# Attention layer followed by a top-2 routed eight-expert feed-forward

A Trainium2 kernel in raw Bass, and a series of changes to it. Each change is traced through the code, then its result is given.

The kernel runs 16 sequences of 512 rows as 64 attention units, each unit being one group of four heads, and each period of the main loop has eight steps. TensorE, ScalarE, VectorE, Pool and the sync queue each run their own program, ordered only by semaphores. Projections, scores and other small products pass through three PSUM banks in the order of `ring_at`: TensorE counts a filled bank in `s_ring_ready` and ScalarE counts an emptied one in `s_ring_done`. Projected queries and keys land in `full`, are split into three bf16 planes in `qk_parts` (by VectorE for sequence 0 and by Pool for the others), and go through DRAM to the score operands. The inputs `xT_sb` are double-buffered per sequence, and rows sent to experts are worked through in tiles after the attention loop.

## The inputs

The reference program's inputs, by name, type and shape:

~~~text
L0_attn_x: float32 [16, 512, 128]
L0_attn_Wq: float32 [128, 128]
L0_attn_bq: float32 [128]
L0_attn_Wk: float32 [128, 128]
L0_attn_bk: float32 [128]
L0_attn_Wv: float32 [128, 128]
L0_attn_bv: float32 [128]
L0_attn_Wo: float32 [128, 128]
L0_attn_bo: float32 [128]
L0_ffn_gate_w: float32 [8, 128]
L0_ffn_w1: float32 [8, 512, 128]
L0_ffn_w2: float32 [8, 128, 512]
L0_ffn_w3: float32 [8, 512, 128]
~~~

## The kernel

This version passes the check below. Parts that the changes do not touch are left out, as marked.

~~~python
from contextlib import ExitStack
import numpy as np
import concourse.bass as bass
from concourse import mybir
P = 128
NB, L, D = 16, 512, 128
NH = 16
DK = D // NH
NT = NB * L
QC = L // P
HG = 4
NG = NH // HG
VW = 32
PARTS = 3
KR = PARTS * PARTS * DK
KPLANES = 2 * PARTS
MB = 3
MR = 2
E, F = 8, 512
FC = F // P
HALVES = 2
TK = HALVES * P
REGION = NT + TK
FULL = 2 * NT // TK - (E - 1)
TILES = FULL + (2 * NT - FULL * TK) // P + E - 1
ROUTED = NB - 3
FIRST = 2 * ROUTED * L // TK - (E - 1)
ROW = 132
SKIP = 1 << 20
IDLE = 24
WARMING = (16, 96)
EPS = 1e-5
JITTER2 = 0.02
SCALE = float(1.0 / np.sqrt(np.float32(DK)))
BIG = 3.0e38
def layer(nc, xT, x, wqT, wkT, wvT, woT, bq, bk, bv, bo, gateT, w1T, w3T, w2T, out):
    f32, bf16, i32 = mybir.dt.float32, mybir.dt.bfloat16, mybir.dt.int32
    ALU, ACT, AXX = mybir.AluOpType, mybir.ActivationFunctionType, mybir.AxisListType.X
    q_parts_d = nc.dram_tensor("q_parts_d", [2, PARTS, DK, NH * L], bf16).ap()
    k_parts_d = nc.dram_tensor("k_parts_d", [2, KPLANES, DK, NH * L], bf16).ap()
    y_d = nc.dram_tensor("y_d", [2 * NT, D], f32).ap()
    rows_d = nc.dram_tensor("rows_d", [E * REGION + E * TK, ROW], f32).ap()
# ... lines 43 to 46 left out
    with ctx:
        def sb(name, shape, dt=f32):
            return ctx.enter_context(nc.sbuf_tensor(name + "_sb", shape, dt))
        def sem(name):
            return ctx.enter_context(nc.semaphore(name))
        regions = [sb(f"region{n}", [P, E * F]) for n in range(4)]
        QS = [regions[n][:, :].bitcast(bf16).rearrange("p (h q) -> p h q", h=NH) for n in (0, 1)]
        KS = [regions[n][:, :].bitcast(bf16).rearrange("p (h q) -> p h q", h=NH) for n in (2, 3)]
        W1, W3, W2 = regions[0], regions[2], regions[1]
        pt_flat = [sb(f"probs{n}", [P, HG * QC * L]) for n in range(2)]
        PT = [t[:, :].rearrange("p (j c q) -> p j c q", j=HG, c=QC) for t in pt_flat]
# ... lines 58 to 72 left out
        QM, KM = ([t[:, n, :] for n in range(MB)] for t in maxima_sb)
        full = [sb(f"full_{n}", [P, L]) for n in "qk"]
        qk_parts = [sb(f"{n}_parts", [P, PARTS, L], bf16) for n in "qk"]
        VE = [sb(f"values{n}", [P, QC, NH, VW]) for n in range(2)]
# ... lines 77 to 81 left out
        TN = sb("TN", [P, NG, L // VW, VW])
# ... lines 83 to 91 left out
        LL = sb("logits", [P, 2, QC, E])
# ... lines 93 to 97 left out
        H = sb("H", [P, 2, QC, E])
# ... lines 99 to 110 left out
        XE = [sb(f"sent{n}", [P, QC, 2, ROW]) for n in range(2)]
# ... lines 112 to 116 left out
        def table(words):
            first = table_at[0]
            table_at[0] += words
            return table_words[:, first:table_at[0]]
# ... lines 121 to 125 left out
        def psum(name, banks):
            return ctx.enter_context(nc.psum_tensor(name, [P, banks, L], f32))
# ... lines 128 to 130 left out
        def carve(n, at, words):
            return pt_flat[n][:, at:at + words]
        RING, YRING = 6, 3
        values_flat = VE[0][:, :, :, :].rearrange("p c h v -> p (c h v)")
        XG = [values_flat[:, n * HALVES * ROW:(n + 1) * HALVES * ROW].rearrange("p (w r) -> p w r", w=HALVES)
              for n in range(RING)]
        parts_flat = [t[:, :, :].rearrange("p t q -> p (t q)").bitcast(f32) for t in qk_parts]
        XGT = [parts_flat[1][:, n * TK:(n + 1) * TK] for n in range(2)]
        XB = [QM[0].bitcast(f32), QM[1].bitcast(f32),
              values_flat[:, RING * HALVES * ROW:RING * HALVES * ROW + TK], parts_flat[1][:, 2 * TK:3 * TK]]
        BRING = len(XB)
        at = 0
        SG = [carve(0, at + n * FC * TK, FC * TK).rearrange("p (c q) -> p c q", c=FC) for n in range(2)]
        at += 2 * FC * TK
        HH = [carve(0, at + n * FC * TK, FC * TK).rearrange("p (c q) -> p c q", c=FC) for n in range(2)]
        at += 2 * FC * TK
        YO = [carve(0, at + n * TK, TK).rearrange("p (w d) -> p w d", w=HALVES) for n in range(YRING)]
# ... lines 148 to 150 left out
        def tile_by_expert(first, last):
            words = (last - first) * E
            return [parts_flat[0][0:1, n * words:(n + 1) * words].rearrange("p (t e) -> p t e", e=E) for n in range(2)]
        FRING, RRING, FSTATS = 8, 7, 4
        def carve3(n):
            return carve(1, n * L, L).rearrange("p (c d) -> p c d", c=QC)
        Y0, Y1 = ([carve3(FRING * k + n) for n in range(FRING)] for k in range(2))
        RES = [regions[3][:, n * L:(n + 1) * L].rearrange("p (c d) -> p c d", c=QC) for n in range(RRING)]
        def statistics(at, words):
            first = RRING * L + FSTATS * QC * at
            return regions[3][:, first:first + FSTATS * QC * words]
        f_stats = statistics(0, 6).rearrange("p (n c w) -> p n c w", n=FSTATS, w=6)
        f_meanvar = statistics(6, 2).rearrange("p (n c w) -> p n c w", n=FSTATS, w=2)
        f_vareps, f_negmean, f_rstd, f_shift = (statistics(8 + n, 1).rearrange("p (n c) -> p n c", n=FSTATS)
                                                for n in range(4))
        sum_ps = [mx_ps[:, n, :] for n in range(4)] + [t[:, 0, :] for t in ring_ps]
        SUMS_HELD = len(sum_ps)
        s_weights_qk, s_weights_qk_last = sem("weights_qk"), 16 * 2
        s_biases_qk = sem("biases_qk")
        s_weights, s_weights_last = sem("weights"), 16 * 8
        s_const, s_woh = sem("constants"), sem("halved_wo")
        s_pre, s_logits, s_mags = sem("gate_sum_step"), sem("logits_done"), sem("magnitudes_done")
        s_ones = sem("rows_of_ones")
        s_pool_const, s_warm = sem("pool_constant"), sem("functions_loaded")
        s_xT, s_x = [sem(f"xT_loaded{n}") for n in range(2)], sem("x_loaded")
# ... lines 176 to 207 left out
        UNITS, STEPS = NB * NG, 2 * QC
        PERIODS = range(-2, NB * NG)
        def is_unit(u):
            return 0 <= u < UNITS
        def is_seq(b):
            return 0 <= b < NB
        BEHIND = {(0, 3): ("k1", 2), (1, 3): ("v0", 1), (1, 5): ("v1", 1), (1, 7): ("px", -2),
                  (2, 5): ("wo0", -1), (2, 7): ("wo1", -1), (3, 3): ("q0", 3), (3, 5): ("q1", 3), (3, 7): ("k0", 3)}
        BEFORE = (("q0", 0), ("q1", 0), ("k0", 0), ("k1", 0))
        ONCE = {(-2, 1): ("gc", 0), (-2, 2): ("gw", 0), (-2, 3): ("v0", 0), (-2, 4): ("v1", 0), (-2, 5): ("q0", 1),
                (-2, 6): ("q1", 1), (-2, 7): ("k0", 1), (-1, 0): ("k1", 1)}
        ROUTE = {(0, 0): range(0, 3), (0, 2): range(3, 6), (0, 4): range(6, 9), (1, 0): range(9, 10), (1, 4): range(10, 13),
                 (2, 0): range(13, 16), (2, 4): range(16, 19), (3, 0): range(19, 20)}
        ring_at, ring_count = {}, 0
        for what in BEFORE:
            ring_at[what] = ring_count
            ring_count += 1
# ... lines 225 to 241 left out
        TAIL_RING = {(1, 1): ("px", NB - 2), (5, 0): ("wo0", NB - 1), (5, 1): ("wo1", NB - 1),
                     (15, 1): ("px", NB - 1)}
        TAIL = ring_count
        for what in TAIL_RING.values():
            ring_at[what] = ring_count
            ring_count += 1
        def half(name):
            return slice(L // 2 * int(name[1]), L // 2 * (int(name[1]) + 1))
        def bank_of(n):
            return ring_ps[n % 3 if n < TAIL else 2][:, 0, :]
        def qk_loaded(u):
            return s_qk_loaded[u % (2 * NG)], UNIT_LOADS * (u // (2 * NG) + 1)
        def maxima_in(u):
            return s_maxima_in[u % MB], MAXIMA_LOADS * (u // MB + 1)
        def stored(b, which):
            return s_parts_stored[which], STORES[which] * (b + 1)
        def first_stored(which):
            return s_first_stored[which], 16 * (which + 1)
        def score_rows(t, g):
            return t[0:KR, HG * g:HG * (g + 1), :]
        def score_queries(b, g):
            return q_parts_d[b % 2, :, :, HG * g * L:HG * (g + 1) * L].rearrange("t d q -> (t d) q")\
                .unsqueeze(1).to_broadcast([PARTS * DK, PARTS, HG * L])
        def score_keys(b, g):
            first = k_parts_d[b % 2, 1:1 + PARTS, :, HG * g * L:HG * (g + 1) * L]
            return bass.AP(first.tensor, first.offset, [[NH * L, PARTS * DK], [DK * NH * L, PARTS], [1, HG * L]])
        def maxima_rows(t, u, r):
            return t[u % MB][r:P:2, :]
        def maxima_queries(u):
            b, g = divmod(u, NG)
            first = q_parts_d[b % 2, 0:2, :, HG * g * L:HG * (g + 1) * L]
            return bass.AP(first.tensor, first.offset, [[L, HG], [NH * L, 2 * DK], [1, L]])
        def maxima_keys(u, r):
            b, g = divmod(u, NG)
            first = k_parts_d[b % 2, r:r + 2, :, HG * g * L:HG * (g + 1) * L]
            return bass.AP(first.tensor, first.offset, [[L, HG], [NH * L, 2 * DK], [1, L]])
        def split_no(b, which):
            return 2 * (b - 1) + which
        def split_done(b, which):
            return (s_first_split, 8 - which) if b == 0 else (s_split, split_no(b, which) + 1)
        def halves(t):
            return HALVES if t < FULL else 1
        def rows_in(t):
            return s_xg[t % RING], 16 * (t // RING + 1)
        def blocks_in(t):
            return s_xb_in[t % BRING], 16 * (P // VW) * (t // BRING + 1)
        def blocks(t):
            return XB[t % BRING][:, 0:P * halves(t)]
        def rows_out(t):
            return s_y_out[t % YRING], 16 * sum(halves(n) for n in range(t % YRING, t + 1, YRING))
        def is_tile(t):
            return 0 <= t < TILES
        SPARE, SENT = 16, 16 * 2 * QC
        NORM, LN, RT, SENT_STEPS, OFFS = 8, 2 * QC, 20, QC + 3, QC + 1
        block = ctx.enter_context(nc.Block())
        @block.sync
        def _(sp):
            def load_xT(b):
                if is_seq(b - 2):
                    sp.wait_ge(s_ring_ready, ring_at["v1", b - 2] + 1)
                sp.dma_start(xT_sb[b % 2][:, :], xT[:, b * L:(b + 1) * L]).then_inc(s_xT[b % 2], 16)
            load_xT(0)
            sp.dma_start(wk_sb[:, :], wkT).then_inc(s_weights_qk, 16)
            load_xT(1)
            for dst, src in ((wvg_sb[:, 0:D], wvT), (gate_sb[:, :], gateT)):
                sp.dma_start(dst, src).then_inc(s_weights, 16)
            for j in range(HG):
                sp.dma_start(wo_sb[VW * j:VW * (j + 1), :],
                             woT.rearrange("(g j d) n -> j g d n", j=HG, d=DK)[j]).then_inc(s_weights, 16)
            sp.dma_start(bv_sb[:, :], bv.to_broadcast([P, D])).then_inc(s_weights, 16)
            sp.dma_start(bo_sb[:, :], bo.to_broadcast([P, D])).then_inc(s_weights, 16)
            def by_head(planes):
                return planes.rearrange("t d (h q) -> (d h) t q", q=L)
            def load_x(b):
                if is_seq(b - 1):
                    sp.wait_ge(s_ysum, b)
                sp.dma_start(x_sb[:, :, :], x_b[b]).then_inc(s_x, 16)
            def store_parts(b, which):
# ... lines 320 to 323 left out
                if which == 0:
                    sp.dma_start(by_head(q_parts_d[b % 2]), qk_parts[0][:, :, :]).then_inc(s_parts_stored[0], 16)
                else:
                    for n, (i, j) in enumerate(((0, 1), (0, 2), (1, 0))):
                        parts = qk_parts[1][:, i:j + 1:j - i, :] if i < j else qk_parts[1][:, i::-1, :]
                        sp.dma_start(by_head(k_parts_d[b % 2, 2 * n:2 * n + 2]), parts).then_inc(s_parts_stored[1], 16)
            def load_maxima(u):
                b, g = divmod(u, NG)
                if g == 0:
                    for which in range(2):
                        sp.wait_ge(*(stored(b, which) if b > 0 else first_stored(which)))
                if u >= MB:
                    sp.wait_ge(s_mx_ready, QC * (u - MB + 1))
                s_loaded = maxima_in(u)[0]
                for r in range(2):
                    if u > 0:
                        sp.dma_start(maxima_rows(QM, u, r), maxima_queries(u)).then_inc(s_loaded, 16)
                    sp.dma_start(maxima_rows(KM, u, r), maxima_keys(u, r)).then_inc(s_loaded, 16)
            def load_qk(u):
# ... lines 343 to 346 left out
                if is_unit(u - 2 * NG):
                    sp.wait_ge(s_ring_ready, ring_at["st", u - 2 * NG, 15] + 1)
                else:
                    sp.wait_ge(s_ones, b % 2 + 1)
# ... lines 351 to 360 left out
            def load_weights(u, s_loaded, *weights):
                sp.wait_ge(s_ring_ready, ring_at["st", u, 15] + 1)
                words = slice(E * F // NG * (u % NG), E * F // NG * (u % NG + 1))
                for dst, src in weights:
                    sp.dma_start(dst[:, words], src[:, words]).then_inc(s_loaded, 16)
            sp.wait_ge(s_first_split, 3)
            sp.dma_start(by_head(q_parts_d[0, 0:2]), qk_parts[0][:, 0:2, :]).then_inc(s_first_stored[0], 16)
            sp.wait_ge(s_first_split, 4)
            sp.dma_start(by_head(k_parts_d[0, 2:3]), qk_parts[1][:, 0:1, :]).then_inc(s_first_stored[1], 16)
            sp.wait_ge(s_first_split, 6)
            sp.dma_start(by_head(k_parts_d[0, 0:2]), qk_parts[1][:, 0:2, :]).then_inc(s_first_stored[1], 16)
            load_maxima(0)
            load_maxima(1)
            sp.wait_ge(*split_done(0, 1))
            for plane in (3, 4, 5):
                sp.dma_start(by_head(k_parts_d[0, plane:plane + 1]), qk_parts[1][:, 5 - plane:6 - plane, :])\
                  .then_inc(s_parts_stored[1], 16)
            sp.wait_ge(*split_done(0, 0))
            sp.dma_start(by_head(q_parts_d[0, 2:3]), qk_parts[0][:, 2:3, :]).then_inc(s_parts_stored[0], 16)
            load_maxima(2)
            for u in (0, 1):
# ... lines 382 to 407 left out
            def pad_end(e):
                sp.wait_ge(s_ends, 1)
                end = sp.value_load(end_i[0:1, e:e + 1], min_val=0, max_val=E * REGION - TK)
                sp.dma_start(rows_d[bass.ds(end, P), :], padrow[:, :]).then_inc(s_pad, 16)
# ... lines 412 to 416 left out
            def first_row(t):
                return sp.value_load(row0_i[0:1, t:t + 1], min_val=0, max_val=E * REGION + (E - 1) * TK)
# ... lines 419 to 455 left out
            def final_store(b):
                sp.wait_ge(s_f_norm, b + 1)
                sp.dma_start(out_f[b], RES[b % RRING]).then_inc(s_f_stored[b % RRING], 16)
# ... lines 459 to 468 left out
        def _(pe):
            def ring_bank(*what):
                n = ring_at[what]
                if n >= 3:
                    pe.wait_ge(s_ring_done, n - 2 if n < TAIL else n)
                return bank_of(n)
            def maxima(u, c):
                n = QC * u + c
                if n >= 1:
                    pe.wait_ge(s_mx_done, n)
                if c == 0:
                    pe.wait_ge(*maxima_in(u))
                q, k = QM[u % MB], KM[u % MB]
                for j in range(HG):
                    rows = slice(VW * j, VW * (j + 1))
                    last = nc.tensor.matmul(mx_ps[:, j, :], q[rows, P * c:P * (c + 1)], k[rows, :], start=True, stop=True)
                last.then_inc(s_mx_ready, 1)
            def scores(u, i):
                b, g = divmod(u, NG)
                h, c = HG * g + i // QC, i % QC
                bank = ring_bank("st", u, i)
                if i == 0:
                    pe.wait_ge(*qk_loaded(u))
                    pe.wait_ge(s_m_loaded[u % 2], 16 * MR * (u // 2 + 1))
                nc.tensor.matmul(bank, KS[b % 2][0:KR + MR, h, P * c:P * (c + 1)],
                                 QS[b % 2][0:KR + MR, h, :], start=True, stop=True).then_inc(s_ring_ready, 1)
            def values(u, c):
                b, g = divmod(u, NG)
                if c == 0:
                    if u > 0:
                        pe.wait_ge(s_acc_drained, u)
                    pe.wait_ge(s_v_step, 3 * (b + 1))
                pe.wait_ge(s_ring_done, ring_at["st", u, (HG - 1) * QC + c] + 1)
                for j in range(HG):
                    last = nc.tensor.matmul(acc_ps[VW * j:VW * (j + 1), 0, :], VE[b % 2][:, c, HG * g + j, :],
                                            PT[u % 2][:, j, c, :], start=(c == 0), stop=(c == QC - 1))
                if c == QC - 1:
                    last.then_inc(s_pv_ready, 1)
            def negmax_to_rows(u):
                bank = ring_bank("mT", u)
                pe.wait_ge(s_mx_done, QC * (u + 1))
                nc.tensor.transpose(bank[0:HG * QC, 0:P], rowmax[u % 2][:, :], ident[:, :])\
                  .then_inc(s_ring_ready, 1)
            def behind(name, b):
                bank = ring_bank(name, b)
                if name in ("q0", "q1", "k0", "k1"):
                    if name == "q0":
                        pe.wait_ge(s_xT[b % 2], 16 * (b // 2 + 1))
                        if b == 0:
                            pe.wait_ge(s_weights_qk, s_weights_qk_last)
                    last = nc.tensor.matmul(bank[:, 0:L // 2], (wq_sb if name[0] == "q" else wk_sb)[:, :],
                                            xT_sb[b % 2][:, half(name)], start=True, stop=True)
                elif name == "gc":
                    pe.wait_ge(s_weights, s_weights_last)
                    pe.wait_ge(s_const, 1)
                    pe.wait_ge(s_woh, 1)
                    nc.tensor.matmul(bank[:, 0:E], centre[:, :], gate_sb[:, :], start=True, stop=True)
                    nc.tensor.transpose(bank[:, P:2 * P], wog_sb[:, 0:D], ident[:, :])
                    last = nc.tensor.transpose(bank[:, 2 * P:3 * P], bo_sb[:, :], ident[:, :])
                elif name == "gw":
                    pe.wait_ge(s_ring_done, ring_at["gc", b] + 1)
                    for n in range(2):
                        last = nc.tensor.matmul(bank[:, E * n:E * (n + 1)], ysum[:, n, :], wvg_sb[:, D:D + E],
                                                start=True, stop=True)
                elif name in ("v0", "v1"):
                    for i in range(QC // 2):
                        c = QC // 2 * int(name[1:]) + i
                        last = nc.tensor.matmul(bank[:, (D + E) * i:(D + E) * (i + 1)], xT_sb[b % 2][:, P * c:P * (c + 1)],
                                                wvg_sb[:, :], start=True, stop=True)
                elif name in ("wo0", "wo1"):
                    pe.wait_ge(s_at, b + 1)
                    if b == 0:
                        pe.wait_ge(s_ring_done, ring_at["gw", 0] + 1)
                    for i in range(QC // 2):
                        c = QC // 2 * int(name[2:]) + i
                        last = nc.tensor.matmul(bank[:, (D + E) * i:(D + E) * (i + 1)], attnT[:, P * c:P * (c + 1)],
                                                wog_sb[:, :], start=True, stop=True)
                elif name == "px":
                    pe.wait_ge(s_rt, RT * b + 12)
                    nc.tensor.matmul(bank[:, 0:QC * E], upper[:, :], Hs[:, :, :], start=True, stop=True)
                    last = nc.tensor.matmul(bank[:, QC * E:2 * QC * E], ones[:, :], Hs[:, :, :],
                                            start=True, stop=True)
                last.then_inc(s_ring_ready, 1)
# ... lines 552 to 559 left out
            for p in PERIODS:
                b, g = divmod(p, NG)
                for k in range(STEPS):
                    c = k // 2
                    if k % 2 == 0 and is_unit(p + 2):
                        maxima(p + 2, c)
                        if p + 2 in (0, 1):
                            for n in range(8):
                                nc.tensor.matmul(acc_ps[:, 0, :], QM[p + 2][:, 0:P], KM[p + 2][:, :], start=True, stop=True)
                    if is_unit(p):
                        scores(p, 2 * k)
                    if k % 2 == 1 and is_unit(p - 1):
                        values(p - 1, c)
                    if p == 0:
# ... lines 574 to 606 left out
            def tile_down(t):
                if t == 0:
                    pe.wait_ge(s_tab_done, 1)
                    pe.wait_ge(s_ring_done, TAIL)
                if t == FIRST:
                    pe.wait_ge(s_tab_done, 3)
# ... lines 613 to 649 left out
                    last = nc.tensor.matmul(sum_ps[b % SUMS_HELD], ident[:, :], part[b % FRING].rearrange("p c d -> p (c d)"),
                                            start=(n == 0), stop=(n == 1))
                last.then_inc(s_f_sum, 1)
        @block.scalar
        def _(act):
            nc.scalar.dma_start(wq_sb[:, :], wqT).then_inc(s_weights_qk, 16)
            for dst, src in ((bq_sb, bq), (bk_sb, bk)):
                nc.scalar.dma_start(dst[:, :], src).then_inc(s_biases_qk, 16)
            act.wait_ge(s_pool_const, 1)
            nc.scalar.activation(warm[:, :], ones[:, 0:1], ACT.Identity).then_inc(s_warm, 1)
            act.wait_ge(s_biases_qk, 16 * 2)
            def ring_bank(*what):
                act.wait_ge(s_ring_ready, ring_at[what] + 1)
                return bank_of(ring_at[what])
            def exp_chunk(u, i):
                if i == 0 and u >= 2:
                    act.wait_ge(s_pv_ready, u - 1)
                nc.scalar.activation(PT[u % 2][:, i // QC, i % QC, :], ring_bank("st", u, i),
                                     ACT.Exp, scale=SCALE).then_inc(s_ring_done, 1)
            def negmax_rows(u):
                if u >= 2:
                    act.wait_ge(s_m_split, u - 1)
                nc.scalar.activation(negmax[u % 2][:, :], ring_bank("mT", u)[0:HG * QC, 0:P], ACT.Copy)\
                  .then_inc(s_ring_done, 1)
            def behind(name, b):
                if name == "gc":
                    act.wait_ge(s_weights, s_weights_last)
                    nc.scalar.activation(wog_sb[:, 0:D], wo_sb[:, :], ACT.Copy, scale=0.5).then_inc(s_woh, 1)
                bank = ring_bank(name, b)
                if name in ("q0", "q1", "k0", "k1"):
                    which = int(name[0] == "k")
                    if b > 0:
                        act.wait_ge(*split_done(b - 1, which))
                    done = nc.scalar.activation(full[which][:, half(name)], bank[:, 0:L // 2], ACT.Identity,
                                                bias=(bq_sb, bk_sb)[which][:, 0:1])
                elif name == "gc":
                    nc.scalar.activation(wvg_sb[:, D:D + E], bank[:, 0:E], ACT.Copy)
                    done = nc.scalar.activation(ysum[:, 0:2, :], bank[:, P:3 * P].rearrange("p (n d) -> p n d", n=2), ACT.Copy)
                elif name == "gw":
                    nc.scalar.activation(wog_sb[:, D:D + E], bank[:, 0:E], ACT.Copy)
                    done = nc.scalar.activation(bog_sb[:, :], bank[:, E:2 * E], ACT.Copy)
                elif name in ("v0", "v1"):
                    chunks = slice(QC // 2 * int(name[1:]), QC // 2 * (int(name[1:]) + 1))
                    if b < 2:
                        act.wait_ge(s_cleared, b + 1)
                    if b >= 2:
                        act.wait_ge(s_pv_ready, NG * (b - 1))
                    if b >= 3:
                        act.wait_ge(s_pre, 2 * (b - 2))
                    rows = bank[:, 0:QC // 2 * (D + E)].rearrange("p (c d) -> p c d", c=QC // 2)
                    nc.scalar.activation(xgate[b % 3][:, chunks, :], rows[:, :, D:D + E], ACT.Copy)
                    done = nc.scalar.activation(VE[b % 2][:, chunks, :, DK:2 * DK],
                                                rows[:, :, 0:D].rearrange("p c (h d) -> p c h d", h=NH), ACT.Copy)
                elif name in ("wo0", "wo1"):
                    chunks = slice(QC // 2 * int(name[2:]), QC // 2 * (int(name[2:]) + 1))
                    if b > 0:
                        act.wait_ge(s_ysum, b)
                        act.wait_ge(s_pre, 2 * b)
                    done = nc.scalar.activation(attn_out[:, chunks, :], bank[:, 0:QC // 2 * (D + E)]
                                                .rearrange("p (c d) -> p c d", c=QC // 2), ACT.Copy)
                elif name == "px":
                    done = nc.scalar.activation(prefix[:, :, :, :], bank[:, 0:2 * QC * E]
                                                .rearrange("p (s c e) -> p s c e", s=2, c=QC), ACT.Copy)
                done.then_inc(s_ring_done, 1)
            def magnitudes(b):
                act.wait_ge(s_logits, b + 1)
                if b > 0:
                    act.wait_ge(s_rt, RT * b)
                nc.scalar.activation(mags[:, :, :], LL[:, 0, :, :], ACT.Abs).then_inc(s_mags, 1)
            def routing_exp(b):
                act.wait_ge(s_rt, RT * b + 8)
                nc.scalar.activation(expd[:, :, :, :], dist[:, :, :, :], ACT.Exp, scale=-1.0).then_inc(s_expd, 1)
            def normed_rows(b, c):
                if c == 0:
                    act.wait_ge(s_rstd, 4 * (b + 1))
                nc.scalar.activation(XE[b % 2][:, c, 0, 0:D], ysum[:, c, :], ACT.Identity, scale=rstd[:, c:c + 1],
                                     bias=shift[:, c:c + 1]).then_inc(s_sent_step, 1)
            def copy_weights(t):
                if t >= 2:
                    act.wait_ge(s_lin, 2 * (t - 1))
                if t == FIRST:
                    act.wait_ge(s_tab_done, 3)
                expert = act.value_load(woff_i[0:1, t:t + 1], min_val=0, max_val=(E - 1) * F)
                for to, held in ((W1T, W1), (W3T, W3)):
                    nc.scalar.activation(to[t % 2], held[:, bass.ds(expert, F)], ACT.Copy, scale=2.0)\
                      .then_inc(s_w_copied, 1)
            for what in BEFORE:
                behind(*what)
            act.wait_ge(*first_stored(0))
            for r in range(2):
                nc.scalar.dma_start(maxima_rows(QM, 0, r), maxima_queries(0)).then_inc(maxima_in(0)[0], 16)
            for p in PERIODS:
                b, g = divmod(p, NG)
                for k in range(STEPS):
                    if is_unit(p):
# ... lines 745 to 760 left out
                    if (p, k) == (UNITS - 1, 5):
                        act.wait_ge(s_tab_done, 1)
                        act.wait_ge(s_w13, 16 * 2 * NG)
                        act.wait_ge(*split_done(NB - 1, 1))
                        copy_weights(0)
            for t in range(TILES):
                if is_tile(t + 1):
                    copy_weights(t + 1)
                if t == 0:
                    magnitudes(NB - 2)
                    routing_exp(NB - 2)
                act.wait_ge(s_up, t + 1)
                if t == 0:
                    act.wait_ge(s_pv_ready, UNITS - 1)
                n = P * halves(t)
                nc.scalar.activation(SG[t % 2][:, :, 0:n], up_ps[:, :, 0:n], ACT.Silu).then_inc(s_silu, 1)
# ... lines 777 to 786 left out
            for b in range(NB):
                act.wait_ge(s_f_rstd, 3 * (b + 1))
                if b >= RRING:
                    act.wait_ge(s_f_stored[b % RRING], 16 * (b // RRING))
                for c in range(QC):
                    last = nc.scalar.activation(RES[b % RRING][:, c, :], sum_ps[b % SUMS_HELD][:, P * c:P * (c + 1)],
# ... lines 793 to 795 left out
        @block.vector
        def _(dve):
            V = nc.vector
            two_ones = float(np.array([0x3F803F80], np.uint32).view(np.float32)[0])
            V.memset(regions[2][64:P, :], two_ones).then_inc(s_ones, 1)
            def lead(which):
                exact, parts, n = full[which], qk_parts[which], 3 * which
                dve.wait_ge(s_ring_done, ring_at[("q1", "k1")[which], 0] + 1)
                V.tensor_copy(parts[:, 0, :], exact[:, :]).then_inc(s_first_split, 1)
                dve.wait_ge(s_first_split, n + 1)
                V.tensor_tensor(exact[:, :], exact[:, :], parts[:, 0, :], ALU.subtract).then_inc(s_first_split, 1)
                dve.wait_ge(s_first_split, n + 2)
                V.tensor_copy(parts[:, 1, :], exact[:, :]).then_inc(s_first_split, 1)
            def rest(which):
                exact, parts = full[which], qk_parts[which]
                dve.wait_ge(s_first_split, 6 + (which == 0))
                V.tensor_tensor(parts[:, 2, :], exact[:, :], parts[:, 1, :], ALU.subtract).then_inc(s_first_split, 1)
            lead(0)
            lead(1)
            rest(1)
            rest(0)
            V.memset(regions[3][64:P, :], two_ones).then_inc(s_ones, 1)
            def maxima(u, c):
                n = QC * u + c
                if c == 0 and u >= 2:
                    dve.wait_ge(s_ring_ready, ring_at["mT", u - 2] + 1)
                dve.wait_ge(s_mx_ready, n + 1)
                V.tensor_reduce(rowmax[u % 2][:, :].rearrange("p (j c) -> p j c", c=QC)[:, :, c], mx_ps[:, :, :], axis=AXX,
                                op=ALU.max, negate=True).then_inc(s_mx_done, 1)
            def sums_by_query(u):
                b, g = divmod(u, NG)
# ... lines 827 to 830 left out
            SUMS = TN[:, :, :, :].rearrange("p g c v -> p (g c) v")
# ... lines 832 to 836 left out
            def reciprocals(b):
                dve.wait_ge(s_norm, NORM * b + 2)
                V.reciprocal(recips[:, 0, :], recips[:, 0, :]).then_inc(s_norm, 1)
            def attn_to_rows(b):
                dve.wait_ge(s_norm, NORM * (b + 1))
                if b > 0:
                    dve.wait_ge(s_ring_ready, ring_at["wo1", b - 1] + 1)
                V.transpose(attnT[:, :], attn[:, :, :, :].rearrange("p c g d -> p (c g d)")).then_inc(s_at, 1)
            def ln_stats(b, chunks):
                dve.wait_ge(s_ysum, b + 1)
                for c in chunks:
                    V.bn_stats(stats[:, c, :], ysum[:, c, :]).then_inc(s_ln, 1)
# ... lines 849 to 856 left out
            def per_chunk(x):
                return x.unsqueeze(2).to_broadcast([P, QC, E])
            def per_choice(x):
                return x.unsqueeze(1).to_broadcast([P, 2, QC, E])
            def route(rb, step):
                par = rb % 2
                def rt(n):
                    dve.wait_ge(s_rt, RT * rb + n)
# ... lines 865 to 922 left out
            def tb(ins):
                step_of_tab[0] += 1
                ins.then_inc(s_tab, 1)
                dve.wait_ge(s_tab, step_of_tab[0])
            def whole_tiles(n, rows):
                tb(V.tensor_copy(tabi[:, :], n))
                tb(V.tensor_scalar(tabi[:, :], tabi[:, :], rows.bit_length() - 1, None, ALU.logical_shift_right))
                tb(V.tensor_copy(tiles, tabi[:, :]))
# ... lines 931 to 940 left out
                def by_tile(x):
                    return x.unsqueeze(1).to_broadcast([1, last - first, E])
# ... lines 943 to 991 left out
            LAST_ROUTES = ((UNITS - 2, 4), (UNITS - 1, 0))
# ... lines 993 to 1122 left out
        def _(pool):
            G = nc.gpsimd
            step_of = [0]
            def cst(ins):
                step_of[0] += 1
                ins.then_inc(s_pool_const, 1)
                pool.wait_ge(s_pool_const, step_of[0])
# ... lines 1130 to 1151 left out
            def split_negmax(u):
                pool.wait_ge(s_ring_done, ring_at["mT", u] + 1)
                if u >= 2:
                    pool.wait_ge(s_m_loaded[u % 2], 16 * MR * (u // 2))
                G.tensor_copy(negmax_parts[u % 2][:, 0, :], negmax[u % 2][:, :]).then_inc(s_m_split_step, 1)
                pool.wait_ge(s_m_split_step, u + 1)
                G.tensor_tensor(negmax_parts[u % 2][:, 1, :], negmax[u % 2][:, :], negmax_parts[u % 2][:, 0, :],
                                ALU.subtract).then_inc(s_m_split, 1)
            def split_lead(b, which):
                n = split_no(b, which)
                exact, parts = full[which], qk_parts[which]
                pool.wait_ge(s_ring_done, ring_at[("q1", "k1")[which], b] + 1)
                pool.wait_ge(*stored(b - 1, which))
                if b == 1:
                    pool.wait_ge(*first_stored(which))
                G.tensor_copy(parts[:, 0, :], exact[:, :]).then_inc(s_split_step, 1)
                pool.wait_ge(s_split_step, 3 * n + 1)
                G.tensor_tensor(exact[:, :], exact[:, :], parts[:, 0, :], ALU.subtract).then_inc(s_split_step, 1)
            def split_rest(b, which):
                n = split_no(b, which)
                exact, parts = full[which], qk_parts[which]
                pool.wait_ge(s_split_step, 3 * n + 2)
                G.tensor_copy(parts[:, 1, :], exact[:, :]).then_inc(s_split_step, 1)
                pool.wait_ge(s_split_step, 3 * n + 3)
                G.tensor_tensor(parts[:, 2, :], exact[:, :], parts[:, 1, :], ALU.subtract).then_inc(s_split, 1)
            def values_with_bias(b):
                VEb = VE[b % 2]
                pool.wait_ge(s_ring_done, ring_at["v1", b] + 1)
                if b == 0:
                    pool.wait_ge(s_weights, s_weights_last)
                G.tensor_tensor(VEb[:, :, :, 0:DK], VEb[:, :, :, DK:2 * DK],
                                bv_sb[:, :].rearrange("p (h d) -> p h d", h=NH).unsqueeze(1)
                                           .to_broadcast([P, QC, NH, DK]), ALU.add).then_inc(s_v_step, 1)
            def values_without_key0(b):
                VEb = VE[b % 2]
                pool.wait_ge(s_v_step, 3 * b + 1)
                G.tensor_scalar(VEb[:, 0, :, DK:2 * DK], VEb[:, 0, :, 0:DK], notkey0[:, 0:1], None,
                                ALU.mult).then_inc(s_v_step, 1)
                G.tensor_copy(VEb[:, 1:QC, :, DK:2 * DK], VEb[:, 1:QC, :, 0:DK]).then_inc(s_v_step, 1)
            SUMS = TN[:, :, :, :].rearrange("p g c v -> p (g c) v")
            z = SUMS[:, :, 2 * DK]
            product, second, inverse2 = (recips[:, n, :] for n in range(3))
            def by_head(t):
                return t[:, :, :, :].rearrange("p g c d -> p (g c) d")
            def per_head(n):
                return recips[:, n, :].unsqueeze(2).to_broadcast([P, NG * L // VW, DK])
            def product_of_sums(b):
                pool.wait_ge(s_norm, NORM * b + 1)
                G.tensor_tensor(product, second, z, ALU.mult).then_inc(s_norm, 1)
            def normalise_second(b):
# ... lines 1202 to 1204 left out
                G.tensor_tensor(product, product, second, ALU.mult).then_inc(s_norm, 1)
                G.tensor_tensor(by_head(T2), SUMS[:, :, DK:2 * DK], per_head(2), ALU.mult).then_inc(s_norm, 1)
            def normalise_first(b):
                pool.wait_ge(s_norm, NORM * b + 6)
                G.tensor_tensor(by_head(T1), SUMS[:, :, 0:DK], per_head(0), ALU.mult).then_inc(s_norm, 1)
            def normalised_sum(b):
                pool.wait_ge(s_norm, NORM * b + 7)
# ... lines 1212 to 1231 left out
            def inverse_deviation(b):
# ... lines 1233 to 1248 left out
                G.tensor_tensor(LL[:, 0, :, :], pregate[:, :, :],
                                rstd[:, :].unsqueeze(2).to_broadcast([P, QC, E]), ALU.mult).then_inc(s_logits, 1)
                G.tensor_tensor(shift[:, :], meanvar[:, :, 0], rstd[:, :], ALU.mult).then_inc(s_rstd, 1)
                pool.wait_ge(s_rstd, 4 * b + 3)
                G.tensor_scalar(shift[:, :], shift[:, :], -1.0, None, ALU.mult).then_inc(s_rstd, 1)
            def finish_sent(b):
                first, second = XE[b % 2][:, :, 0, 0:D], XE[b % 2][:, :, 1, 0:D]
                pool.wait_ge(s_sent_step, SENT_STEPS * b + QC)
                G.tensor_copy(second, first).then_inc(s_sent_step, 1)
                G.tensor_copy(XE[b % 2][:, :, :, D].bitcast(i32).rearrange("p c s -> p s c"), dest[:, :, :])\
                 .then_inc(s_sent_step, 1)
                pool.wait_ge(s_sent_step, SENT_STEPS * b + QC + 2)
                G.tensor_scalar(dest[:, :, :], dest[:, :, :], float(L), None, ALU.add).then_inc(s_sent_step, 1)
            def count_rows(b):
                pool.wait_ge(s_ring_done, ring_at["px", b] + 1)
                if b > 0:
                    pool.wait_ge(s_rt, RT * (b - 1) + 18)
                if b == ROUTED + 1:
                    pool.wait_ge(s_tab_done, 1)
                if b > 0:
                    pool.wait_ge(s_offs, OFFS * b)
                G.tensor_copy(offs[:, 0, :], offs[:, QC, :] if b > 0 else eoff[:, :]).then_inc(s_offs, 1)
                for c in range(QC):
                    pool.wait_ge(s_offs, OFFS * b + 1 + c)
# ... lines 1273 to 1279 left out
            def store_spare_rows():
                r = E * REGION
                G.dma_start(rows_d[r:r + E * TK, :].rearrange("(e p) w -> p e w", p=P),
                            padrow[:, :].unsqueeze(1).to_broadcast([P, E * HALVES, ROW])).then_inc(s_scattered, 16)
            def clear(n):
                cst(G.memset(VE[n][:, :, :, :], 0.0))
                cst(G.memset(VE[n][:, :, :, 2 * DK:2 * DK + 2], 1.0))
                cst(G.tensor_scalar(VE[n][:, 0, :, 2 * DK + 1], VE[n][:, 0, :, 2 * DK + 1], notkey0[:, 0:1],
                                    None, ALU.mult))
                G.memset(XE[n][:, :, :, :], 0.0).then_inc(s_cleared, 1)
            def beside_reduction(p, w):
                if is_unit(p + 2):
                    pool.wait_ge(s_mx_ready, QC * (p + 2) + w + 1)
            def chunk(n):
                return n // QC, range(n % QC, n % QC + 1)
            def scatter_chunk(b, n):
                if is_seq(b):
                    scatter(b, *chunk(n))
            pool.wait_ge(*split_done(0, 0))
            clear(0)
            clear(1)
            values_with_bias(0)
            values_without_key0(0)
            split_lead(1, 0)
            split_rest(1, 0)
            beside_reduction(-1, 1)
            split_negmax(0)
            split_lead(1, 1)
            split_rest(1, 1)
            for p in PERIODS[2:]:
                b, g = divmod(p, NG)
                if p == 2:
                    store_spare_rows()
                if g == 0:
# ... lines 1314 to 1318 left out
                        split_negmax(p + 1)
                    scatter_chunk(b - 3, 0)
                    beside_reduction(p, 2)
                    if is_seq(b + 2):
                        split_rest(b + 2, 0)
                    beside_reduction(p, 3)
                    if is_seq(b + 2):
                        split_lead(b + 2, 1)
                    scatter_chunk(b - 3, 1)
                elif g == 1:
                    beside_reduction(p, 0)
                    if is_seq(b - 2):
                        finish_sent(b - 2)
                    scatter_chunk(b - 3, 2)
                    beside_reduction(p, 1)
                    if is_unit(p + 1):
                        split_negmax(p + 1)
                    if is_seq(b - 1):
# ... lines 1337 to 1423 left out
_SHAPES = {
# ... lines 1425 to 1428 left out
def kernel(**inputs):
# ... lines 1430 to 1433 left out
    def by_element(t):
        return t.reshape(NH, DK, -1).swapaxes(0, 1).reshape(t.shape)
# ... lines 1436 to 1448 left out
    args = [nc.dram_tensor(k, list(_SHAPES[k]), mybir.dt.float32, kind="ExternalInput").ap() for k in _SHAPES]
    out = nc.dram_tensor("out", [NT, D], mybir.dt.float32, kind="ExternalOutput").ap()
# ... lines 1451 to 1454 left out
~~~

## The check

Each version is built for the chip and then run in the instruction-level simulator with its race detector on. The run must end, and the outputs must be finite and agree with the reference within bounds. A version can fail by a data race (a PSUM bank conflict among them), a semaphore race, a deadlock, NaN or inf, wrong values, a read of memory that it has not written, or a refusal by the build. The simulator fills memory that was never written with NaN and refuses most reads of bytes that still belong to an earlier tile.

## Change 1, to the kernel above

~~~diff
--- before.py
+++ after.py
@@ -211,11 +211,11 @@
             return 0 <= u < UNITS
         def is_seq(b):
             return 0 <= b < NB
-        BEHIND = {(0, 3): ("k1", 2), (1, 3): ("v0", 1), (1, 5): ("v1", 1), (1, 7): ("px", -2),
-                  (2, 5): ("wo0", -1), (2, 7): ("wo1", -1), (3, 3): ("q0", 3), (3, 5): ("q1", 3), (3, 7): ("k0", 3)}
-        BEFORE = (("q0", 0), ("q1", 0), ("k0", 0), ("k1", 0))
+        BEHIND = {(0, 3): ("k0", 2), (0, 5): ("k1", 2), (0, 7): ("k2", 2), (1, 3): ("v0", 1), (1, 5): ("v1", 1), (1, 7): ("px", -2),
+                  (2, 5): ("wo0", -1), (2, 7): ("wo1", -1), (3, 3): ("q0", 3), (3, 5): ("q1", 3), (3, 7): ("q2", 3)}
+        BEFORE = (("q0", 0), ("q1", 0), ("q2", 0), ("k0", 0), ("k1", 0), ("k2", 0))
         ONCE = {(-2, 1): ("gc", 0), (-2, 2): ("gw", 0), (-2, 3): ("v0", 0), (-2, 4): ("v1", 0), (-2, 5): ("q0", 1),
-                (-2, 6): ("q1", 1), (-2, 7): ("k0", 1), (-1, 0): ("k1", 1)}
+                (-2, 6): ("q1", 1), (-2, 7): ("q2", 1), (-1, 0): ("k0", 1), (-1, 1): ("k1", 1), (-1, 2): ("k2", 1)}
         ROUTE = {(0, 0): range(0, 3), (0, 2): range(3, 6), (0, 4): range(6, 9), (1, 0): range(9, 10), (1, 4): range(10, 13),
                  (2, 0): range(13, 16), (2, 4): range(16, 19), (3, 0): range(19, 20)}
         ring_at, ring_count = {}, 0
@@ -245,8 +245,9 @@
         for what in TAIL_RING.values():
             ring_at[what] = ring_count
             ring_count += 1
-        def half(name):
-            return slice(L // 2 * int(name[1]), L // 2 * (int(name[1]) + 1))
+        def third(name):
+            edges = (0, 176, 344, L)
+            return slice(edges[int(name[1])], edges[int(name[1]) + 1])
         def bank_of(n):
             return ring_ps[n % 3 if n < TAIL else 2][:, 0, :]
         def qk_loaded(u):
@@ -511,13 +512,13 @@
                   .then_inc(s_ring_ready, 1)
             def behind(name, b):
                 bank = ring_bank(name, b)
-                if name in ("q0", "q1", "k0", "k1"):
+                if name in ("q0", "q1", "q2", "k0", "k1", "k2"):
                     if name == "q0":
                         pe.wait_ge(s_xT[b % 2], 16 * (b // 2 + 1))
                         if b == 0:
                             pe.wait_ge(s_weights_qk, s_weights_qk_last)
-                    last = nc.tensor.matmul(bank[:, 0:L // 2], (wq_sb if name[0] == "q" else wk_sb)[:, :],
-                                            xT_sb[b % 2][:, half(name)], start=True, stop=True)
+                    last = nc.tensor.matmul(bank[:, third(name)], (wq_sb if name[0] == "q" else wk_sb)[:, :],
+                                            xT_sb[b % 2][:, third(name)], start=True, stop=True)
                 elif name == "gc":
                     pe.wait_ge(s_weights, s_weights_last)
                     pe.wait_ge(s_const, 1)
@@ -676,11 +677,11 @@
                     act.wait_ge(s_weights, s_weights_last)
                     nc.scalar.activation(wog_sb[:, 0:D], wo_sb[:, :], ACT.Copy, scale=0.5).then_inc(s_woh, 1)
                 bank = ring_bank(name, b)
-                if name in ("q0", "q1", "k0", "k1"):
+                if name in ("q0", "q1", "q2", "k0", "k1", "k2"):
                     which = int(name[0] == "k")
                     if b > 0:
                         act.wait_ge(*split_done(b - 1, which))
-                    done = nc.scalar.activation(full[which][:, half(name)], bank[:, 0:L // 2], ACT.Identity,
+                    done = nc.scalar.activation(full[which][:, third(name)], bank[:, third(name)], ACT.Identity,
                                                 bias=(bq_sb, bk_sb)[which][:, 0:1])
                 elif name == "gc":
                     nc.scalar.activation(wvg_sb[:, D:D + E], bank[:, 0:E], ACT.Copy)
@@ -800,7 +801,7 @@
             V.memset(regions[2][64:P, :], two_ones).then_inc(s_ones, 1)
             def lead(which):
                 exact, parts, n = full[which], qk_parts[which], 3 * which
-                dve.wait_ge(s_ring_done, ring_at[("q1", "k1")[which], 0] + 1)
+                dve.wait_ge(s_ring_done, ring_at[("q2", "k2")[which], 0] + 1)
                 V.tensor_copy(parts[:, 0, :], exact[:, :]).then_inc(s_first_split, 1)
                 dve.wait_ge(s_first_split, n + 1)
                 V.tensor_tensor(exact[:, :], exact[:, :], parts[:, 0, :], ALU.subtract).then_inc(s_first_split, 1)
@@ -1160,7 +1161,7 @@
             def split_lead(b, which):
                 n = split_no(b, which)
                 exact, parts = full[which], qk_parts[which]
-                pool.wait_ge(s_ring_done, ring_at[("q1", "k1")[which], b] + 1)
+                pool.wait_ge(s_ring_done, ring_at[("q2", "k2")[which], b] + 1)
                 pool.wait_ge(*stored(b - 1, which))
                 if b == 1:
                     pool.wait_ge(*first_stored(which))
@@ -1322,11 +1323,11 @@
                     if is_seq(b + 2):
                         split_rest(b + 2, 0)
                     beside_reduction(p, 3)
-                    if is_seq(b + 2):
-                        split_lead(b + 2, 1)
                     scatter_chunk(b - 3, 1)
                 elif g == 1:
                     beside_reduction(p, 0)
+                    if is_seq(b + 2):
+                        split_lead(b + 2, 1)
                     if is_seq(b - 2):
                         finish_sent(b - 2)
                     scatter_chunk(b - 3, 2)
~~~

The change computes each query and key projection in three column pieces given by `third`, re-places them in `BEFORE`, `ONCE` and `BEHIND`, and moves `split_lead(b + 2, 1)` into group 1. Two things are to be checked: whether the ring order and the waits on `q2` and `k2` cover every column of `full` before a split reads it, and whether the moved `split_lead` closes no cycle of waits.

`third` cuts at `(0, 176, 344, L)`, so the three pieces write columns 0–175, 176–343 and 344–511 of `full[which]`. `BEFORE` numbers them 0 to 5, and `ONCE` and `BEHIND` also place `q2` and `k2` last. Each piece ends in one `done.then_inc(s_ring_done, 1)` on ScalarE, whose queue is strict FIFO by the Trainium skill (PSUM — Partial Sum Buffer). `lead` waits for 3 and 6, and `split_lead` for the place of `q2` or `k2` plus one, so all 512 columns are covered. At period -1 `ONCE` uses steps 0, 1, 2 and `BEHIND` uses 3, 5, 7. `q0`, which waits on `s_xT`, stays first.

The moved `split_lead(b + 2, 1)` stands behind `beside_reduction(p, 0)`, hence behind `maxima(p + 2, 0)`, which TensorE issues after `k2` at `(0, 7)`. ScalarE's `k2` needs `split_done(b + 1, 1)`, the preceding key split in Pool's order (for b = 0, `split_rest(1, 1)` ahead of the loop). The `split_negmax(p + 1)` that follows in group 1 serves group 2's scores. Everything awaited lies earlier, so no circle closes.

Verdict: it passes the check.

Result: the version passed the check.

## Change 2, on top of change 1

~~~diff
--- before.py
+++ after.py
@@ -1161,7 +1161,7 @@
             def split_lead(b, which):
                 n = split_no(b, which)
                 exact, parts = full[which], qk_parts[which]
-                pool.wait_ge(s_ring_done, ring_at[("q2", "k2")[which], b] + 1)
+                pool.wait_ge(s_ring_done, ring_at[("q1", "k1")[which], b] + 1)
                 pool.wait_ge(*stored(b - 1, which))
                 if b == 1:
                     pool.wait_ge(*first_stored(which))
~~~

The change makes `split_lead` on the Pool queue wait on `s_ring_done` for `q1` or `k1` instead of `q2` or `k2`. Two things are to be checked: whether ScalarE's write of the third piece into `full[which]` is ordered before the `tensor_copy` that reads all of it, and whether that write is ordered before the in-place subtract on `full[which]`.

ScalarE fills `full[which]` in three activations, and `third("q2")` is columns 344 to 511. For sequence 1, `ONCE` places `q0`, `q1`, `q2` at `(-2, 5)`, `(-2, 6)`, `(-2, 7)`, so `ring_at["q1", 1] + 1` is reached while the activation for `q2` is still to come. The first user is `split_lead(1, 0)`, whose `G.tensor_copy(parts[:, 0, :], exact[:, :])` reads all 512 columns. Its other waits, `stored(0, 0)` and `first_stored(0)`, count stores of sequence 0's planes, which follow VectorE's splits and say nothing of `q2`. The read of the last 168 columns is therefore unordered with ScalarE's write of them.

The in-place subtract waits for `s_split_step` at `3 * n + 1`, which is 1 for `split_no(1, 0)` = 0. That increment is the copy's own. The `q2` activation waits only for its bank and for `split_done(0, 0)`, work on sequence 0. So the subtract and the `q2` write are a second unordered pair on `full[0]`. The copy stands first on the Pool queue, so the race on `full[0]` is met there.

Verdict: it fails with a data race.

Result: the version failed with a data race.

~~~text
RaceCondition: Single-core race (core 0)
READ(full_q_sb) without proper synchronization with prior op WRITE(full_q_sb) which is Activation instruction #24, but this READ is only synchronized with Activation instructions through #23.
Prior Instruction I-14065 : ACT Activation wait:S[first_split]>=8 out=[dt.float32@full_q_sb_set+344:[[512, 128], [1, 168]]] in=[dt.float32@ring_ps0_set+344:[[512, 128], [1, 168]], dt.float32@bq_sb_set:[[1, 128], [1, 1]], 1, 0] func=ActivationFunctionType.Identity  update:S[ring_done]++1
Current Instruction I-22012 :  PL TensorCopy wait:S[first_q_stored]>=16 out=[dt.bfloat16@q_parts_sb_set:[[1536, 128], [1, 512]]] in=[dt.float32@full_q_sb_set:[[512, 128], [1, 512]]]  update:S[qk_split_step]++1
~~~

## Change 3, to the kernel above

~~~diff
--- before.py
+++ after.py
@@ -28,7 +28,7 @@
 ROW = 132
 SKIP = 1 << 20
 IDLE = 24
-WARMING = (16, 96)
+WARMING = (16, 80)
 EPS = 1e-5
 JITTER2 = 0.02
 SCALE = float(1.0 / np.sqrt(np.float32(DK)))
@@ -166,7 +166,8 @@
         sum_ps = [mx_ps[:, n, :] for n in range(4)] + [t[:, 0, :] for t in ring_ps]
         SUMS_HELD = len(sum_ps)
         s_weights_qk, s_weights_qk_last = sem("weights_qk"), 16 * 2
-        s_biases_qk = sem("biases_qk")
+        s_biases_qk = [sem(f"bias_{n}") for n in "qk"]
+        s_first_cast = sem("first_keys_cast")
         s_weights, s_weights_last = sem("weights"), 16 * 8
         s_const, s_woh = sem("constants"), sem("halved_wo")
         s_pre, s_logits, s_mags = sem("gate_sum_step"), sem("logits_done"), sem("magnitudes_done")
@@ -303,13 +304,6 @@
             load_xT(0)
             sp.dma_start(wk_sb[:, :], wkT).then_inc(s_weights_qk, 16)
             load_xT(1)
-            for dst, src in ((wvg_sb[:, 0:D], wvT), (gate_sb[:, :], gateT)):
-                sp.dma_start(dst, src).then_inc(s_weights, 16)
-            for j in range(HG):
-                sp.dma_start(wo_sb[VW * j:VW * (j + 1), :],
-                             woT.rearrange("(g j d) n -> j g d n", j=HG, d=DK)[j]).then_inc(s_weights, 16)
-            sp.dma_start(bv_sb[:, :], bv.to_broadcast([P, D])).then_inc(s_weights, 16)
-            sp.dma_start(bo_sb[:, :], bo.to_broadcast([P, D])).then_inc(s_weights, 16)
             def by_head(planes):
                 return planes.rearrange("t d (h q) -> (d h) t q", q=L)
             def load_x(b):
@@ -365,11 +359,18 @@
                     sp.dma_start(dst[:, words], src[:, words]).then_inc(s_loaded, 16)
             sp.wait_ge(s_first_split, 3)
             sp.dma_start(by_head(q_parts_d[0, 0:2]), qk_parts[0][:, 0:2, :]).then_inc(s_first_stored[0], 16)
-            sp.wait_ge(s_first_split, 4)
+            sp.wait_ge(s_first_cast, 1)
             sp.dma_start(by_head(k_parts_d[0, 2:3]), qk_parts[1][:, 0:1, :]).then_inc(s_first_stored[1], 16)
-            sp.wait_ge(s_first_split, 6)
+            sp.wait_ge(s_first_split, 5)
             sp.dma_start(by_head(k_parts_d[0, 0:2]), qk_parts[1][:, 0:2, :]).then_inc(s_first_stored[1], 16)
             load_maxima(0)
+            for dst, src in ((wvg_sb[:, 0:D], wvT), (gate_sb[:, :], gateT)):
+                sp.dma_start(dst, src).then_inc(s_weights, 16)
+            for j in range(HG):
+                sp.dma_start(wo_sb[VW * j:VW * (j + 1), :],
+                             woT.rearrange("(g j d) n -> j g d n", j=HG, d=DK)[j]).then_inc(s_weights, 16)
+            sp.dma_start(bv_sb[:, :], bv.to_broadcast([P, D])).then_inc(s_weights, 16)
+            sp.dma_start(bo_sb[:, :], bo.to_broadcast([P, D])).then_inc(s_weights, 16)
             load_maxima(1)
             sp.wait_ge(*split_done(0, 1))
             for plane in (3, 4, 5):
@@ -564,7 +565,7 @@
                     if k % 2 == 0 and is_unit(p + 2):
                         maxima(p + 2, c)
                         if p + 2 in (0, 1):
-                            for n in range(8):
+                            for n in range(5 if {(p, k), (p, k + 1)} & ONCE.keys() else 8):
                                 nc.tensor.matmul(acc_ps[:, 0, :], QM[p + 2][:, 0:P], KM[p + 2][:, :], start=True, stop=True)
                     if is_unit(p):
                         scores(p, 2 * k)
@@ -653,11 +654,10 @@
         @block.scalar
         def _(act):
             nc.scalar.dma_start(wq_sb[:, :], wqT).then_inc(s_weights_qk, 16)
-            for dst, src in ((bq_sb, bq), (bk_sb, bk)):
-                nc.scalar.dma_start(dst[:, :], src).then_inc(s_biases_qk, 16)
+            for which, (dst, src) in enumerate(((bq_sb, bq), (bk_sb, bk))):
+                nc.scalar.dma_start(dst[:, :], src).then_inc(s_biases_qk[which], 16)
             act.wait_ge(s_pool_const, 1)
             nc.scalar.activation(warm[:, :], ones[:, 0:1], ACT.Identity).then_inc(s_warm, 1)
-            act.wait_ge(s_biases_qk, 16 * 2)
             def ring_bank(*what):
                 act.wait_ge(s_ring_ready, ring_at[what] + 1)
                 return bank_of(ring_at[what])
@@ -680,6 +680,8 @@
                     which = int(name[0] == "k")
                     if b > 0:
                         act.wait_ge(*split_done(b - 1, which))
+                    elif name[1] == "0":
+                        act.wait_ge(s_biases_qk[which], 16)
                     done = nc.scalar.activation(full[which][:, half(name)], bank[:, 0:L // 2], ACT.Identity,
                                                 bias=(bq_sb, bk_sb)[which][:, 0:1])
                 elif name == "gc":
@@ -735,6 +737,8 @@
                       .then_inc(s_w_copied, 1)
             for what in BEFORE:
                 behind(*what)
+            act.wait_ge(s_ring_done, ring_at["k1", 0] + 1)
+            nc.scalar.activation(qk_parts[1][:, 0, :], full[1][:, :], ACT.Copy).then_inc(s_first_cast, 1)
             act.wait_ge(*first_stored(0))
             for r in range(2):
                 nc.scalar.dma_start(maxima_rows(QM, 0, r), maxima_queries(0)).then_inc(maxima_in(0)[0], 16)
~~~

The change adds a ScalarE cast of the first keys signalled by `s_first_cast`, splits the bias semaphore, moves the weight loads behind `load_maxima(0)`, and alters waits and warming. Two things are to be checked: whether that cast is ordered against `lead(1)` on `full[1]` and `qk_parts[1][:, 0, :]`, and whether `s_first_split` at 5 implies that both planes stored next are written.

The new ScalarE cast waits for `s_ring_done` at `ring_at["k1", 0] + 1`, which is 4, reads `full[1]` and writes `qk_parts[1][:, 0, :]`. `lead(1)` is unchanged: it waits for the same 4, and its `V.tensor_copy(parts[:, 0, :], exact[:, :])` writes the same plane. `s_first_cast` is awaited only by the sync queue, and ScalarE awaits no `s_first_split` before the cast. One count releases both engines, and neither waits for the other, so the two writes of plane 0 of `qk_parts[1]` race. The harm is real: VectorE next subtracts in place on `full[1]`, and a late cast would store the remainder as the leading part.

On `s_first_split`, `lead(0)` gives counts 1 to 3, and `lead(1)` gives 4 for its copy, 5 for its subtract and 6 for writing `parts[:, 1, :]`. The sync queue at 5 stores `qk_parts[1][:, 0:2, :]`, so plane 1 may be read before its write. That second fault needs five VectorE increments, whereas the clashing writes of plane 0 come at the fourth, so the clash is met first.

Verdict: it fails with a data race.

Result: the version failed with a data race.

~~~text
RaceCondition: Single-core race (core 0)
WRITE(k_parts_sb) without proper synchronization with prior op WRITE(k_parts_sb) which is DVE instruction #5, but this WRITE is only synchronized with DVE instructions through #0.
Prior Instruction I-18564 : DVE TensorCopy wait:S[ring_done]>=4 out=[dt.bfloat16@k_parts_sb_set:[[1536, 128], [1, 512]]] in=[dt.float32@full_k_sb_set:[[512, 128], [1, 512]]]  update:S[first_split]++1
Current Instruction I-13941 : ACT Activation wait:S[ring_done]>=4 out=[dt.bfloat16@k_parts_sb_set:[[1536, 128], [1, 512]]] in=[dt.float32@full_k_sb_set:[[512, 128], [1, 512]], 0, 1, 0] func=ActivationFunctionType.Copy  update:S[first_keys_cast]++1
~~~
